# A change to a kernel

A Trainium2 kernel in raw Bass. Each change is traced through the code before it is run; then its result is given, and at the end why.

## The inputs

From the reference program:

~~~python
kernel_name = 'mk_prb_d2_jaxref_r8_3534d8'
~~~

The reference program's inputs, by name, type and shape:

~~~text
L0_attn_inputs: float32 [8, 1024, 128]
L0_attn_key_param_tokens: float32 [512, 128]
L0_attn_value_param_tokens: float32 [512, 128]
L0_ffn_norm_scale: float32 [128]
L0_ffn_wg: float32 [128, 16]
L0_ffn_bg: float32 [16]
L0_ffn_w1: float32 [16, 128, 256]
L0_ffn_b1: float32 [16, 256]
L0_ffn_w2: float32 [16, 128, 128]
L0_ffn_b2: float32 [16, 128]
L1_attn_Wq: float32 [128, 128]
L1_attn_Wk: float32 [128, 128]
L1_attn_Wv: float32 [128, 128]
L1_attn_Wb: float32 [128, 4]
L1_attn_conv_q_w: float32 [128, 1, 4]
L1_attn_conv_k_w: float32 [128, 1, 4]
L1_attn_conv_v_w: float32 [128, 1, 4]
L1_attn_rms_w: float32 [32]
L1_attn_Wo: float32 [128, 128]
L1_ffn_w_gate: float32 [352, 128]
L1_ffn_w_up: float32 [352, 128]
L1_ffn_w_down: float32 [128, 352]
~~~

## The kernel

This version passes the check below. Parts that the changes do not touch are left out, as marked.

~~~python
import math
from contextlib import ExitStack
import numpy as np
import concourse.bass as bass
from concourse import mybir
F32 = mybir.dt.float32
F32R = mybir.dt.float32r
BF16 = mybir.dt.bfloat16
I32 = mybir.dt.int32
ALU = mybir.AluOpType
ACT = mybir.ActivationFunctionType
AX = mybir.AxisListType.X
P = 128
BATCH, SEQ, DIM = 8, 1024, 128
TOKENS = BATCH * SEQ
TILE = 512
SUBS = TILE // P
TILES = TOKENS // TILE
NSUB = TOKENS // P
PARAMS = 512
PC = PARAMS // P
EXPERTS, TOPK = 16, 4
# ... lines 23 to 41 left out
    def step(self, ins):
        self.n += 1
        ins.then_inc(self.sem, 1)
        self.eng.wait_ge(self.sem, self.base + self.n)
def wait_free(eng, sem, t, per_tile, depth=2):
    if isinstance(t, int) and t < depth:
# ... lines 48 to 51 left out
def wait_sent(eng, sems, t, u, per_tile):
    if isinstance(t, int) and t < 2:
        return
    eng.wait_ge(sems[u], (t // 2) * per_tile)
def wait_before_product(pe, passed, sem, value):
    pe.wait_ge(sem, value)
    pe.sem_inc(passed, 1)
def sweep(eng, tiles, stages, straight_steps=0):
    most = max(lag for lag, _ in stages)
    first = max(most + 2 + (most % 2), straight_steps)
    def straight(s):
        for lag, stage in stages:
            if 0 <= s - lag < tiles:
                stage(s - lag, (s - lag) % 2)
    for s in range(first):
        straight(s)
    with eng.Fori(first // 2, tiles // 2) as i:
        for u in range(2):
            for lag, stage in stages:
                stage(2 * i + (u - lag), (u - lag) % 2)
    for s in range(tiles, tiles + most):
        straight(s)
def written_out(tiles, stages):
    most = max(lag for lag, _ in stages)
    for s in range(tiles + most):
        for lag, stage in stages:
            if 0 <= s - lag < tiles:
                stage(s - lag, (s - lag) % 2)
FP4_STEPS = 8
def fp4(eng, chain, x, out, inv, scale, tmp, groups):
# ... lines 82 to 84 left out
    chain.step(eng.tensor_reduce(scale, v(x), AX, ALU.max, apply_absolute_value=True))
# ... lines 86 to 91 left out
    chain.step(eng.tensor_tensor(out, out, tmp, ALU.subtract))
# ... lines 93 to 96 left out
    chain.step(eng.tensor_reduce(scale, v(x), AX, ALU.max, apply_absolute_value=True))
# ... lines 98 to 101 left out
def fp4_round(eng, chain, x, over, neg_scale, groups):
    v = x.rearrange("p (g k) -> p g k", k=FP4)
    chain.step(eng.scalar_tensor_tensor(x, over, FP4_SHIFT * FP4_ONE, x, ALU.add, ALU.add))
    chain.step(eng.scalar_tensor_tensor(x, over, FP4_SHIFT * FP4_ONE, x, ALU.add, ALU.subtract))
    return eng.tensor_tensor(v, v, neg_scale.unsqueeze(2).to_broadcast([neg_scale.shape[0], groups, FP4]), ALU.mult)
def tile_of(ap, t, u):
    half = slice(GROUPS // 2 * u, GROUPS // 2 * u + GROUPS // 2)
    return ap[half, :, bass.ds(t // 2 * GROUP, GROUP)].rearrange("g p t -> p g t")
# ... lines 110 to 113 left out
def two_blocks_kernel(nc, x, key, value, norm_scale, wg, bg, w1, b1, w2, b2,
                      Wq, Wk, Wv, Wb, conv_q, conv_k, conv_v, rms_w, Wo, w_gate, w_up, w_down, out):
    with ExitStack() as ctx:
        def keep(name, shape, dt=F32):
            return ctx.enter_context(nc.sbuf_tensor(name, shape, dt))
# ... lines 119 to 147 left out
        kept = dict(
# ... lines 149 to 154 left out
            gate=scratch("gate_scratch", [EXPERTS, TOKENS]),
        )
        early = ctx.enter_context(ExitStack())
        def first(name, shape, dt=F32):
            return early.enter_context(nc.sbuf_tensor(name, shape, dt))
        w.update(
            keyT=first("keyT", [P, PARAMS]),
            value=first("value", [P, PC, DIM]),
            gram_wg=first("gram_wg", [P, DIM + EXPERTS]),
            bg=first("bg_rows", [P, EXPERTS]),
            w1_raw=first("w1_raw", [P, EXPERTS, 2 * DIM]),
            scale_col=first("scale_col", [P, 1]),
            w2=first("w2s", [P, EXPERTS, DIM]),
            b1=first("b1s", [P, 2, EXPERTS]),
            b2=first("b2s", [EXPERTS, DIM]),
        )
        with ExitStack() as front:
            f = dict(
                xmT=front.enter_context(nc.sbuf_tensor("xmT", [P, TOKENS], F32)),
                gate=kept["gate"],
            )
            with ExitStack() as raw:
                def until_experts(name, shape, dt=F32):
                    return raw.enter_context(nc.sbuf_tensor(name, shape, dt))
# ... lines 179 to 184 left out
                setup_pass(nc, w, x, key, value, norm_scale, wg, bg, w1, b1, w2, b2,
                           Wq, Wk, Wv, Wb, conv_q, conv_k, conv_v, rms_w, Wo, w_gate, w_up, w_down)
                f.update(
                    xsT=until_experts("xsT", [P, TOKENS]),
                    logits=until_experts("logits", [P, NSUB, EXPERTS]),
# ... lines 190 to 198 left out
def setup_pass(nc, w, x, key, value, norm_scale, wg, bg, w1, b1, w2, b2,
               Wq, Wk, Wv, Wb, conv_q, conv_k, conv_v, rms_w, Wo, w_gate, w_up, w_down):
    with ExitStack() as ctx:
        def sb(name, shape, dt=F32):
            return ctx.enter_context(nc.sbuf_tensor(name, shape, dt))
# ... lines 204 to 207 left out
        b1_raw = sb("b1_raw", [EXPERTS, 2 * DIM])
        scale_col, rms_col, w1_raw = w["scale_col"], w["rms_col"], w["w1_raw"]
        wo_raw, gu_raw, down_raw = w["wo_raw"], w["gu_raw"], w["down_raw"]
        wg_raw = sb("wg_raw", [P, EXPERTS])
# ... lines 212 to 228 left out
        def _(block):
            @block.sync
            def _(sp):
# ... lines 232 to 234 left out
                sp.dma_start(w["value"][:, :, :], value.rearrange("(c p) d -> p c d", p=P)).then_inc(w["late"], 16)
                sp.dma_start(w1_raw[:, :, :], w1.rearrange("e h f -> h e f")).then_inc(w["late"], 16)
                sp.dma_start(w["w2"][:, :, :], w2.rearrange("e i h -> i e h")).then_inc(w["late"], 16)
# ... lines 238 to 289 left out
            def _(dve):
# ... lines 291 to 315 left out
                dve.tensor_copy(w["keyT"][:, :], ps[0][:, :]).then_inc(taken, 1)
# ... lines 317 to 319 left out
                dve.tensor_copy(w["b1"][:, 0, :], ps[2][:, 0:EXPERTS]).then_inc(taken, 1)
                dve.tensor_scalar(w["b1"][:, 1, :], ps[2][:, EXPERTS:2 * EXPERTS], 1.0, None,
# ... lines 322 to 325 left out
            def _(pe):
# ... lines 327 to 337 left out
                for s in range(2):
                    mm = pe.transpose(ps[2][:, EXPERTS * s:EXPERTS * s + EXPERTS], b1_split[:, s, :],
                                      ident[0:EXPERTS, 0:EXPERTS])
# ... lines 341 to 346 left out
def variance(dve, chain, st, mean, var, diff, tmp):
# ... lines 348 to 350 left out
    chain.step(dve.tensor_tensor(diff[:, :], me, mo, ALU.subtract))
    chain.step(dve.scalar_tensor_tensor(out=diff[:, :], in0=diff[:, :], scalar=0.25, in1=diff[:, :], op0=ALU.mult,
                                        op1=ALU.mult))
    chain.step(dve.tensor_tensor(tmp[:, :], m2e, m2o, ALU.add))
    chain.step(dve.scalar_tensor_tensor(out=var[:, :], in0=tmp[:, :], scalar=1.0 / DIM, in1=diff[:, :],
                                        op0=ALU.mult, op1=ALU.add))
# ... lines 357 to 372 left out
def turn_pass(nc, w, f):
    with ExitStack() as ctx:
        def sb(name, shape, dt=F32):
            return ctx.enter_context(nc.sbuf_tensor(name, shape, dt))
# ... lines 377 to 383 left out
        lg = [sb(f"lg{i}", [P, SUBS, EXPERTS]) for i in range(2)]
# ... lines 385 to 409 left out
        def _(block):
            @block.vector
            def _(dve):
# ... lines 413 to 441 left out
                def centre(t, u):
# ... lines 443 to 445 left out
                    for j in range(SUBS):
                        col = SUBS * t + j
                        dve.tensor_scalar(xm[u][:, j, :], acc[:, bass.ds(col, 1), :].rearrange("p a d -> p (a d)"),
                                          w["mean"][:, bass.ds(col, 1)], w["rr"][:, bass.ds(col, 1)],
                                          ALU.subtract, ALU.mult).then_inc(xm_ready, 1)
                def norms(t, u):
# ... lines 452 to 455 left out
                    z = zl[:, :, 0:2 * (DIM + EXPERTS)].rearrange("p a (b k) -> p a b k", b=2)
                    for a in range(2):
# ... lines 458 to 460 left out
                        dve.tensor_tensor(lg[u][:, 2 * a:2 * a + 2, :], z[:, a, :, DIM:],
                                          w["bg"][:, :].unsqueeze(1).to_broadcast([P, 2, EXPERTS]),
# ... lines 463 to 468 left out
                    dve.tensor_copy(f["logits"][:, bass.ds(SUBS * t, SUBS), :], lg[u][:, :, :]).then_inc(lg_done, 1)
                    chain.step(dve.tensor_copy(f["top"][:, bass.ds(SUBS * t, SUBS), :], top[u][:, :, :]))
# ... lines 471 to 476 left out
                def add(t, u):
# ... lines 478 to 482 left out
                    row = acc[:, bass.ds(SUBS * tile, SUBS), :]
# ... lines 484 to 504 left out
            def _(act):
                def keep_m(t, u):
                    act.wait_ge(m_turned, t + 1)
                    act.activation(f["xmT"][:, bass.ds(TILE * t, TILE)], tr[u][:, :], ACT.Copy).then_inc(m_kept, 1)
                def static_copy(t, u):
                    act.wait_ge(m_turned, t + 1)
                    wait_free(act, z_ready, t, 1)
                    act.activation(mT[u][:, :], tr[u][:, :], ACT.Copy).then_inc(m_static, 1)
                def residual(t, u):
# ... lines 514 to 516 left out
                    for j in range(SUBS):
                        col = SUBS * t + j
                        row = acc[:, bass.ds(col, 1), :].rearrange("p a d -> p (a d)")
                        act.activation(row, row, ACT.Identity, scale=one_rs[:, bass.ds(col, 1)],
                                       bias=nmean[:, bass.ds(col, 1)]).then_inc(acc_done, 1)
                def keep_s(t, u):
                    act.wait_ge(s_turned, t + 1)
                    act.activation(f["xsT"][:, bass.ds(TILE * t, TILE)], trs[:, :], ACT.Copy).then_inc(s_kept, 1)
# ... lines 525 to 538 left out
            def _(pe):
# ... lines 540 to 546 left out
                def project_z(t, u):
                    pe.wait_ge(m_static, t + 1)
                    wait_free(pe, z_read, t, 4, depth=1)
                    n = DIM + EXPERTS
# ... lines 551 to 560 left out
                def score(t):
# ... lines 562 to 565 left out
                    for c in range(PC):
                        if c >= 2 or not (t < 2):
                            pe.wait_ge(gelued, tile * PC + c - 1)
                        pe.matmul(ps_w[c % 2][:, :], w["keyT"][:, P * c:P * c + P],
                                  f["xsT"][:, bass.ds(TILE * tile, TILE)], start=True, stop=True).then_inc(scored, 1)
                def mix(t):
# ... lines 572 to 575 left out
                    for j in range(SUBS):
                        for c in range(PC):
                            mm = pe.matmul(ps_o[:, j, :], gel[:, c, P * j:P * j + P], w["value"][:, c, :],
# ... lines 579 to 585 left out
def tokens_pass(nc, w, f):
    with ExitStack() as ctx:
        def sb(name, shape, dt=F32):
            return ctx.enter_context(nc.sbuf_tensor(name, shape, dt))
        def sem(name):
            return ctx.enter_context(nc.semaphore(name))
        gel = [sb(f"gel{i}", [P, PC, TILE]) for i in range(2)]
        full = [P, NSUB, EXPERTS]
        above, ties, cum, cum2 = sb("above", full), sb("ties", full), sb("cum", full), sb("cum2", full)
        room = sb("room", [P, NSUB])
        gateT = [sb(f"gateT{i}", [EXPERTS, TILE]) for i in range(2)]
        ps_w = [ctx.enter_context(nc.psum_tensor(f"tok_w{i}", [P, TILE], F32)) for i in range(4)]
        ps_o = [ctx.enter_context(nc.psum_tensor(f"tok_o{i}", [P, SUBS, DIM], F32)) for i in range(2)]
        ps_g = ctx.enter_context(nc.psum_tensor("tok_g", [EXPERTS, TILE], F32))
# ... lines 600 to 621 left out
        def _(block):
            @block.vector
            def _(dve):
# ... lines 625 to 632 left out
                def count_ties():
                    a, b = ties, cum
                    for k in range(4):
                        d = 1 << k
                        dve.tensor_tensor(b[:, :, d:], a[:, :, d:], a[:, :, 0:EXPERTS - d], ALU.add)\
# ... lines 638 to 641 left out
                def choose():
# ... lines 643 to 646 left out
                    dve.tensor_tensor(cum[:, :, :], logits[:, :, :], spread(top[:, :, 0]), ALU.subtract)\
# ... lines 648 to 718 left out
            def _(pe):
                def score(n):
                    tile = EARLY + n
                    for c in range(PC):
                        if n >= 1:
                            pe.wait_ge(gelued, (n - 1) * PC + c + 1)
                        pe.matmul(ps_w[c][:, :], w["keyT"][:, P * c:P * c + P],
# ... lines 726 to 737 left out
                            mm = pe.transpose(ps_f[0:n, P * c:P * c + P], down_q[:, at:at + n], w["ident"][:, :])
                    mm.then_inc(w_turned, 1)
                def turn_gates(tile):
                    if tile == 0:
                        pe.wait_ge(parted, 1)
                    else:
                        pe.wait_ge(g_kept, tile)
                    for j in range(SUBS):
                        mm = pe.transpose(ps_g[:, P * j:P * j + P], cum2[:, SUBS * tile + j, :], w["ident"][:, :])
                    mm.then_inc(g_turned, 1)
                def mix(n):
                    pe.wait_ge(gelued, (n + 1) * PC)
                    if n >= 2:
                        pe.wait_ge(added, n - 1)
                    for j in range(SUBS):
                        for c in range(PC):
                            mm = pe.matmul(ps_o[n % 2][:, j, :], gel[n % 2][:, c, P * j:P * j + P], w["value"][:, c, :],
                                           start=(c == 0), stop=(c == PC - 1))
                    mm.then_inc(mixed, 1)
                for s in range(ROUNDS):
                    if s < MIXED_HERE:
                        score(s)
                    for tile in gate_tiles(s)[:1]:
                        turn_gates(tile)
                    if 0 <= s - 1 < MIXED_HERE:
                        mix(s - 1)
                    for tile in gate_tiles(s)[1:]:
                        turn_gates(tile)
                    turn_weights(s)
            @block.sync
            def _(sp):
                for tile in range(TILES):
                    sp.wait_ge(g_kept, tile + 1)
                    sp.dma_start(f["gate"][:, TILE * tile:TILE * tile + TILE], gateT[tile % 2][:, :])\
# ... lines 772 to 790 stand in the diff
        x_lo = [sb(f"x_lo{i}", [P, TILE], F32R) for i in range(2)]
        w1_hi_ready, w1_lo_ready = sem("w1_hi_ready"), sem("w1_lo_ready")
        x_hi_ready, x_lo_ready = sem("x_hi_ready"), sem("x_lo_ready")
# ... lines 794 to 801 stand in the diff
        up_a, up_b, biased = sem("up_a"), sem("up_b"), sem("biased")
        b_copied, b_cut, a_glu = sem("b_copied"), sem("b_cut"), sem("a_glu")
        multiplied, weighted, down, added = sem("multiplied"), sem("weighted"), sem("down"), sem("moe_added")
        counted = sem("moe_counted")
        weights_hi, weights_lo = sem("weights_hi"), sem("weights_lo")
        stats_chain, stats_ready = sem("stats2_chain"), sem("stats2_ready")
# ... lines 808 to 816 stand in the diff
                return w["wb"][:], w["wb_hi"][:], w["wb_lo"][:]
            return w["conv"][:, n, :, :], w["conv_hi"][:, n, :, :], w["conv_lo"][:, n, :, :]
        def before(t, e, k):
            if e >= k:
                return t, e - k
            return None if isinstance(t, int) and t == 0 else (t - 1, e - k + E)
        def tiles(step, tail, eng):
            def tile(t, u, more=True):
                for e in range(E):
                    step(t, u, e, more)
            tile(0, 0)
            tile(1, 1)
            with eng.Fori(1, TILES // 2 - 1) as i:
                for u in range(2):
                    tile(2 * i + u, u)
            tile(TILES - 2, 0)
            tile(TILES - 1, 1, False)
            tail()
        @nc_block(nc)
        def _(block):
            @block.sync
            def _(sp):
                def step(t, parity, e, more):
                    n, cols = t * E + e, bass.ds(TILE * t, TILE)
                    if e == 0:
                        wait_free(sp, biased, t, 1)
                        sp.dma_start(gates[parity][:, :], f["gate"][:, cols]).then_inc(gates_loaded[parity], 16)
                    if before(t, e, 4):
                        sp.wait_ge(weighted, n - 3)
                    sp.dma_start(gate_row[e % 4][:, :], f["gate"][e:e + 1, cols].to_broadcast([P, TILE]))\
                      .then_inc(row_loaded[e % 4], 16)
# ... lines 848 to 853 stand in the diff
            def _(pe):
                def up(t, parity, e):
                    u = e % 2
                    hi, lo = x_hi[parity][:, :], x_lo[parity][:, :]
                    if e == 0:
                        pe.wait_ge(x_lo_ready, t + 1)
                    def product(bank, s):
                        pe.matmul(bank[:, :], w1_hi[:, e, s, :], hi, start=True, stop=False)
                        pe.matmul(bank[:, :], w1_hi[:, e, s, :], lo, start=False, stop=False)
                        return pe.matmul(bank[:, :], w1_lo[:, e, s, :], hi, start=False, stop=True)
                    if isinstance(t, int) and t == 0:
                        pe.wait_ge(w1_lo_ready, e + 1)
                    if before(t, e, 2):
                        pe.wait_ge(a_glu, t * E + e - 1)
                    product(ps_a[u], 0).then_inc(up_a, 1)
                    if before(t, e, 2):
                        pe.wait_ge(b_copied, t * E + e - 1)
# ... lines 871 to 888 stand in the diff
                              skip_group_check=True).then_inc(down_split, 1)
                def bias(t, parity):
                    wait_landed(pe, gates_loaded, t, parity, 16)
                    pe.matmul(ps_y[parity].rearrange("p j d -> p (j d)"), w["b2"][:, :], gates[parity][:, :],
                              start=False, stop=False, skip_group_check=True).then_inc(biased, 1)
                def turn_y(t, parity):
                    pe.wait_ge(y_copied, t + 1)
                    for j in range(SUBS):
                        mm = pe.transpose(ps_y[parity][:, j, :], yT[:, P * j:P * j + P], w["ident"][:, :])
# ... lines 898 to 913 stand in the diff
            @block.scalar
            def _(act):
# ... lines 916 to 929 stand in the diff
                    act.activation(x_hi[parity][:, :], f["xmT"][:, bass.ds(TILE * t, TILE)], ACT.Copy)\
                       .then_inc(x_hi_ready, 1)
                def step(t, parity, e, more):
                    u = e % 2
                    n = t * E + e
                    if isinstance(t, int) and t == 0 and e + 2 < E:
# ... lines 936 to 949 stand in the diff
                    if before(t, e, 2):
                        act.wait_ge(multiplied, n - 1)
                    act.activation(b_raw[u][:, :], ps_b[u][:, :], ACT.Identity, bias=w["b1"][:, 1, e:e + 1])\
                       .then_inc(b_copied, 1)
                    if e == 5 and not (isinstance(t, int) and t == 0):
                        copy_y(t - 1, 1 - parity)
                    if isinstance(t, int) and t == 1 and e in SPLIT_AT:
# ... lines 957 to 971 stand in the diff
                split(1)
                tiles(step, tail, act)
            @block.vector
            def _(dve):
                def cut_b(t, e):
                    u, n = e % 2, t * E + e
                    dve.wait_ge(b_copied, n + 1)
                    dve.tensor_scalar(b_raw[u][:, :], b_raw[u][:, :], 1.0 + LIMIT, 1.0 - LIMIT, ALU.min,
                                      ALU.max).then_inc(b_cut, 1)
                def multiply(t, e):
                    u, n = e % 2, t * E + e
                    dve.wait_ge(a_glu, n + 1)
                    dve.wait_ge(b_cut, n + 1)
                    a = glu_a[e % 4][:, :]
                    dve.scalar_tensor_tensor(a, a, GLU_LIMIT, b_raw[u][:, :], ALU.min, ALU.mult)\
                       .then_inc(multiplied, 1)
                def weigh(t, e):
                    u, n = e % 2, t * E + e
                    dve.wait_ge(multiplied, n + 1)
                    dve.wait_ge(row_loaded[e % 4], 16 * (4 * t + e // 4 + 1))
                    a = glu_a[e % 4][:, :]
                    dve.tensor_tensor(a, a, gate_row[e % 4][:, :], ALU.mult).then_inc(weighted, 1)
                def add(t, parity):
                    dve.wait_ge(y_turned, t + 1)
                    row = acc[:, bass.ds(SUBS * t, SUBS), :]
                    dve.tensor_tensor(row, row, ps_y[parity][:, :, :], ALU.add).then_inc(added, 1)
                def split(e):
                    dve.wait_ge(w1_hi_ready, e + 1)
# ... lines 1000 to 1022 stand in the diff
                        at = bass.ds(SUBS * t + j, 1)
                        dve.bn_stats(w["st"][:, at, :].rearrange("p a k -> p (a k)"),
                                     acc[:, at, :].rearrange("p a k -> p (a k)")).then_inc(counted, 1)
                def step(t, parity, e, more):
                    if isinstance(t, int) and t == 0 and e + 2 < E:
# ... lines 1028 to 1042 stand in the diff
                    if isinstance(t, int) and t == 1 and e - 1 in SPLIT_AT:
                        whole, hi, lo = weights(SPLIT_AT[e - 1])
                        dve.wait_ge(weights_hi, SPLIT_AT[e - 1] + 1)
                        dve.tensor_tensor(lo, whole, hi, ALU.subtract).then_inc(weights_lo, 1)
                    if isinstance(t, int) and t == TILES - 1 and e == 12:
                        dve.wait_ge(counted, SUBS * t)
                        second_stats(dve, Chain(dve, stats_chain, 0), w, slice(0, SUBS * t)).then_inc(stats_ready, 1)
                def tail():
                    cut_b(TILES - 1, E - 1)
# ... lines 1052 to 1064 stand in the diff
def project_pass(nc, w, kept):
    with ExitStack() as ctx:
        def sb(name, shape, dt=F32):
            return ctx.enter_context(nc.sbuf_tensor(name, shape, dt))
        def sem(name):
            return ctx.enter_context(nc.semaphore(name))
        HIST = TAPS - 1
        NT = TILE // CH
        xn = [sb(f"xn{i}", [P, SUBS, DIM]) for i in range(2)]
        xq = [sb(f"xq{i}", [P, SUBS, DIM]) for i in range(2)]
        q_size, q_over, minus_c = sb("q_size", [P, TILE]), sb("q_over", [P, TILE]), sb("q_minus_c", [P, 1])
        half = sb("half", [P, 1])
        QG = TILE // FP4
        q_scale, q_inv = sb("q_scale", [P, QG]), sb("q_inv", [P, QG])
        nT_hi = [sb(f"nT_hi{i}", [P, HIST + TILE], F32R) for i in range(2)]
        nT_lo = [sb(f"nT_lo{i}", [P, HIST + TILE], F32R) for i in range(2)]
        nT_lo_ready = sem("nT_lo_ready")
        qT = [sb(f"qT{i}", [P, TILE]) for i in range(2)]
        silu_k, silu_v = [sb(f"silu_k{i}", [P, TILE]) for i in range(2)], [sb(f"silu_v{i}", [P, TILE]) for i in range(2)]
        tanh_b, beta = [sb(f"tanh_b{i}", [P, TILE]) for i in range(2)], [sb(f"beta{i}", [P, TILE]) for i in range(2)]
        q_rows = sb("q_rows", [P, TILE])
        k_rows = [sb(f"k_rows{i}", [P, TILE]) for i in range(2)]
        sq = [sb(f"sq{k}", [P, TILE]) for k in range(2)]
        n2, inv = sb("n2", [P, NT]), sb("inv_n", [P, NT])
        k_out = [sb(f"k_out{i}", [P, TILE]) for i in range(2)]
        kb_out, q_out = [sb(f"kb_out{i}", [P, TILE]) for i in range(2)], [sb(f"q_out{i}", [P, TILE]) for i in range(2)]
        v_out = [sb(f"v_out{i}", [P, TILE]) for i in range(2)]
        ps_n = ctx.enter_context(nc.psum_tensor("prj_n", [P, TILE], F32))
        ps_q = ctx.enter_context(nc.psum_tensor("prj_q", [P, TILE], F32))
        ps_k = [ctx.enter_context(nc.psum_tensor(f"prj_{i}", [P, TILE], F32)) for i in range(4)]
        stats_chain, stats_ready = sem("stats3_chain"), sem("stats3_ready")
        stats_rooted, stats_shifted = sem("stats3_rooted"), sem("stats3_shifted")
        quant_chain, round_chain, head_chain = sem("quant_chain"), sem("round_chain"), sem("head_chain")
        xq_scaled, q_sized, q_over_ready = sem("xq_scaled"), sem("q_sized"), sem("q_over_ready")
# ... lines 1099 to 1109 left out
        def _(block):
# ... lines 1111 to 1123 left out
            def _(dve):
# ... lines 1125 to 1127 left out
                def quant_max(t, u):
                    dve.wait_ge(xn_ready, (t + 1) * SUBS)
                    if not (isinstance(t, int) and t == 0):
# ... lines 1131 to 1153 left out
                def quant_subtract(t, u):
                    dve.wait_ge(round_chain, 2 * t + 1)
                    x = xq[u][:, :, :].rearrange(flat)
                    dve.scalar_tensor_tensor(x, q_over[:, :], FP4_SHIFT * FP4_ONE, x, ALU.add, ALU.subtract)\
# ... lines 1158 to 1163 left out
                def heads_turn(t, u):
                    wait_sent(dve, stored, t, u, 64)
                    dve.wait_ge(squashed, 4 * t + 4)
                    if not (isinstance(t, int) and t == 0):
# ... lines 1168 to 1179 left out
                def sum_q(t, u):
                    dve.wait_ge(squared, 2 * t + 2)
                    dve.tensor_reduce(w["q_norm2"][:, bass.ds(t, 1), :].rearrange("p a n -> p (a n)"), sums(1),
# ... lines 1183 to 1194 left out
                def lower_n(t, u):
                    dve.wait_ge(nT_ready, t + 1)
                    wait_free(dve, convolved, t, 4)
                    dve.tensor_tensor(nT_lo[u][:, HIST:], ps_n[:, :], nT_hi[u][:, HIST:], ALU.subtract)\
# ... lines 1199 to 1203 left out
            def _(act):
                for part in (nT_hi[0], nT_lo[0]):
                    act.activation(part[:, 0:HIST], w["ident"][:, 0:HIST], ACT.Copy, scale=0.0).then_inc(no_past, 1)
                def normalise(t, u):
                    if isinstance(t, int) and t == 2:
# ... lines 1209 to 1211 left out
                    for j in range(SUBS):
                        at = bass.ds(SUBS * t + j, 1)
# ... lines 1214 to 1219 left out
                def size(t, u):
                    act.wait_ge(xq_scaled, t + 1)
                    if not (isinstance(t, int) and t == 0):
# ... lines 1223 to 1228 left out
                def keep_n(t, u):
                    act.wait_ge(n_turned, t + 1)
                    wait_free(act, convolved, t, 4)
                    act.activation(nT_hi[u][:, HIST:], ps_n[:, :], ACT.Copy).then_inc(nT_ready, 1)
# ... lines 1233 to 1248 left out
                def keep_past(t, u):
                    if u == 0:
                        act.wait_ge(nT_lo_ready, t + 1)
                        if not (isinstance(t, int) and t == 0):
                            act.wait_ge(convolved, 4 * t)
                        for part in (nT_hi, nT_lo):
                            act.activation(part[1][:, 0:HIST], part[0][:, TILE:], ACT.Copy).then_inc(past, 1)
                def keep_q(t, u):
                    act.wait_ge(q_turned, t + 1)
                    wait_sent(act, q_stored, t, u, 16)
                    act.activation(qT[u][:, :], ps_q[:, :], ACT.Copy).then_inc(qT_ready, 1)
# ... lines 1260 to 1263 left out
            def _(pe):
                def turn(t, u):
                    pe.wait_ge(xn_ready, (t + 1) * SUBS)
                    if not (isinstance(t, int) and t == 0):
# ... lines 1268 to 1271 left out
                def turn_q(t, u):
                    pe.wait_ge(xq_ready, t + 1)
                    if not (isinstance(t, int) and t == 0):
# ... lines 1275 to 1278 left out
                def product(bank, hi, lo, u, j, start, stop):
                    pe.matmul(bank[:, :], hi, nT_hi[u][:, j:j + TILE], start=start, stop=False)
                    pe.matmul(bank[:, :], hi, nT_lo[u][:, j:j + TILE], start=False, stop=False)
                    return pe.matmul(bank[:, :], lo, nT_hi[u][:, j:j + TILE], start=False, stop=stop)
                def convolve(t, u, which):
# ... lines 1284 to 1288 left out
                    for k in which:
                        if not (isinstance(t, int) and t == 0):
# ... lines 1291 to 1295 left out
                def betas(t, u):
                    if not (isinstance(t, int) and t == 0):
# ... lines 1298 to 1304 left out
            def _(sp):
                def store_q(t, u):
                    sp.wait_ge(qT_ready, t + 1)
                    sp.dma_start(kept["xq"][:, bass.ds(TILE * t, TILE)], qT[u][:, :]).then_inc(q_stored[u], 16)
# ... lines 1309 to 1324 left out
def delta_pass(nc, w, kept):
    with ExitStack() as ctx:
        def sb(name, shape, dt=F32):
            return ctx.enter_context(nc.sbuf_tensor(name, shape, dt))
        def sem(name):
            return ctx.enter_context(nc.semaphore(name))
        def ps(name, shape):
            return ctx.enter_context(nc.psum_tensor(name, shape, F32))
# ... lines 1333 to 1344 left out
        S = [sb(f"S{h}", [P, HB, HD]) for h in range(2)]
# ... lines 1346 to 1363 left out
        HALF = 11
# ... lines 1365 to 1373 left out
        def _(block):
# ... lines 1375 to 1479 left out
            def _(act):
                def set_eye(g):
                    if g >= 2:
                        act.wait_ge(t_ready, g - 1)
                    act.activation(tinv[g % 2][:, :, :], eye[:, :, :], ACT.Copy).then_inc(eyed, 1)
                def copy_gram(g, quarters):
                    if quarters[0] == 0 and g >= 1:
                        act.wait_ge(l_turned, g)
                    for quarter in quarters:
                        act.wait_ge(grammed, QUARTERS * g + quarter + 1)
                        act.activation(lt[:, :, 8 * quarter:8 * quarter + 8].rearrange("p c n -> p n c"),
                                       ps_g[quarter % 2][:, :, 0, :], ACT.Copy).then_inc(lt_copied, 1)
                def scan(g):
# ... lines 1493 to 1496 left out
                    for c in range(CG):
# ... lines 1498 to 1500 left out
                        for h in range(2):
# ... lines 1502 to 1504 left out
                            act.activation(mid[h][:, :, :], ps_m[h][:, :, :], ACT.Copy).then_inc(mid_ready, 1)
                        for h in range(2):
                            act.wait_ge(s_added, at[h] + 1)
                            chunks = o_buf[g % 2][:, :, :].rearrange("p (b c) t -> p b c t", c=CG)
                            act.activation(chunks[:, HB * h:HB * h + HB, c, :], ps_s[h][:, :, 32:64], ACT.Copy)\
# ... lines 1510 to 1523 left out
            def _(dve):
# ... lines 1525 to 1545 left out
                def subtract(g, j):
                    m = j + 1
                    dve.wait_ge(solve[g % 2], SOLVE * (g // 2) + 2 * j + 1)
                    dve.tensor_tensor(tinv[g % 2][:, m:, 0:m], tinv[g % 2][:, m:, 0:m], prod[g % 2][:, m:, 0:m],
                                      ALU.subtract).then_inc(solve[g % 2], 1)
                def eliminate(*columns):
                    for g, j in columns:
                        multiply(g, j)
                    for g, j in columns:
                        subtract(g, j)
# ... lines 1556 to 1561 left out
                def residue(g, c, h):
# ... lines 1563 to 1570 left out
                    dve.tensor_tensor(rT[h][:, :, :], v, ps_s[h][:, :, 0:32], ALU.subtract).then_inc(rt_ready, 1)
# ... lines 1572 to 1586 left out
                def scan(g):
                    late, soon = g + 1, g + 2
                    alone = iter(range(HALF, CH - 1))
                    beside = iter(range(HALF))
# ... lines 1591 to 1616 left out
                for j in range(HALF):
                    eliminate((0, QUARTERS + j), (1, j))
                for j in range(QUARTERS + HALF, CH - 1):
# ... lines 1620 to 1623 left out
def finish_pass(nc, w, kept, out):
    with ExitStack() as ctx:
        def sb(name, shape, dt=F32):
            return ctx.enter_context(nc.sbuf_tensor(name, shape, dt))
        def sem(name):
            return ctx.enter_context(nc.semaphore(name))
        def ps(name, shape):
            return ctx.enter_context(nc.psum_tensor(name, shape, F32))
# ... lines 1632 to 1656 left out
        down, final, stored = sem("ffn_down"), sem("final"), [sem(f"fin_stored{i}") for i in range(2)]
# ... lines 1658 to 1664 left out
        def _(block):
# ... lines 1666 to 1673 left out
            def _(sp):
                def load(t, u):
                    cols = bass.ds(TILE * t, TILE)
# ... lines 1677 to 1680 left out
                def store(t, u):
                    sp.wait_ge(final, t + 1)
                    sp.dma_start(out.rearrange("b s d -> (b s) d").rearrange("(j p) d -> p j d", p=P)
                                 [:, bass.ds(SUBS * t, SUBS), :], result[u][:, :, :]).then_inc(stored[u], 16)
# ... lines 1685 to 1688 left out
            def _(pe):
                def up_proj(t, u, subtiles):
                    wait_landed(pe, x_loaded, t, u, 16)
                    for j in subtiles:
                        for a, read, done in ((0, silued, gate_up), (1, up_copied, up)):
                            if not (isinstance(t, int) and t == 0 and j < 2):
# ... lines 1695 to 1697 left out
                def turn_h(t, u):
                    pe.wait_ge(h_ready, 2 * (t + 1))
                    if not (isinstance(t, int) and t == 0):
# ... lines 1701 to 1706 left out
                def project(t, u):
                    pe.wait_ge(o_ready, t + 1)
                    pe.wait_ge(h_copied, 3 * (t + 1))
                    if not (isinstance(t, int) and t == 0):
                        pe.wait_ge(final, t)
                    for j in range(SUBS):
                        pe.matmul(ps_f[:, j, :], w["ident"][:, :],
                                  acc[:, bass.ds(SUBS * t + j, 1), :].rearrange("p a d -> p (a d)"),
# ... lines 1715 to 1719 left out
                    mm.then_inc(down, 1)
# ... lines 1721 to 1723 left out
            def _(act):
                def silu(t, u, subtiles):
                    wait_free(act, joined, t, 1)
                    for j in subtiles:
# ... lines 1728 to 1730 left out
                        act.activation(lifted[u][:, j, :], ps_u[1][j % 2][:, 0:FFN], ACT.Copy).then_inc(up_copied, 1)
# ... lines 1732 to 1734 left out
                def copy_h(t, u):
                    for c, (at, n) in enumerate(FCH):
                        act.wait_ge(h_turned, 3 * t + c + 1)
                        if c == 0 and not (isinstance(t, int) and t == 0):
                            act.wait_ge(down, t)
                        act.activation(hT[c][0:n, :], ps_h[c][0:n, :], ACT.Copy).then_inc(h_copied, 1)
                def size_h(t, u):
                    for h in range(2):
                        act.wait_ge(h_scaled, 2 * t + h + 1)
                        if not (isinstance(t, int) and t == 0):
# ... lines 1745 to 1749 left out
                def finish(t, u):
                    act.wait_ge(down, t + 1)
                    wait_sent(act, stored, t, u, 16)
                    act.activation(result[u][:, :, :], ps_f[:, :, :], ACT.Copy).then_inc(final, 1)
# ... lines 1754 to 1757 left out
            def _(dve):
                def turn_o(t, u):
                    wait_landed(dve, o_loaded, t, u, 16)
                    if not (isinstance(t, int) and t == 0):
# ... lines 1762 to 1768 left out
                def mean_o(t, u):
                    dve.wait_ge(o_chain, 3 * t + 1)
                    dve.scalar_tensor_tensor(m2[:, :], w["q_norm2"][:, bass.ds(t, 1), :].rearrange("p a n -> p (a n)"),
# ... lines 1772 to 1777 left out
                def back_o(t, u):
                    dve.wait_ge(o_chain, 3 * t + 3)
                    wait_free(dve, down, t, 1)
# ... lines 1781 to 1790 left out
                def max_h(t, u):
                    dve.wait_ge(joined, t + 1)
                    if not (isinstance(t, int) and t == 0):
# ... lines 1794 to 1819 left out
                def subtract_h(h):
                    def stage(t, u):
                        dve.wait_ge(round_chain, 4 * t + 1 + h)
                        x = half(hid[u], h)
                        dve.scalar_tensor_tensor(x, half(over, h), FP4_SHIFT * FP4_ONE, x, ALU.add, ALU.subtract)\
# ... lines 1825 to 1854 left out
~~~

## The check

Each version is built for the chip and then run in the instruction-level simulator with its race detector on. The run must end, and the outputs must be finite and agree with the reference within bounds. A version can fail by a data race, a semaphore race, a deadlock, NaN or inf, wrong values, a read of memory that it has not written, or a refusal by the build. The simulator fills memory that was never written with NaN and refuses most reads of bytes that still belong to an earlier tile.

## Change 1, to the kernel above

~~~diff
--- before.py
+++ after.py
@@ -772,19 +772,20 @@
                       .then_inc(g_stored[tile % 2], 16)
                 for u in range(2):
                     sp.wait_ge(g_stored[u], 16 * TILES // 2)
+SPLIT = EXPERTS - EXPERTS // 4
 def experts_pass(nc, w, f):
     with ExitStack() as ctx:
         def sb(name, shape, dt=F32):
             return ctx.enter_context(nc.sbuf_tensor(name, shape, dt))
         def sem(name):
             return ctx.enter_context(nc.semaphore(name))
-        b_raw = [sb(f"b_raw{i}", [P, TILE]) for i in range(2)]
+        b_raw = [w["keyT"], sb("b_raw1", [P, TILE])]
         glu_a = [sb(f"glu_a{i}", [P, TILE]) for i in range(4)]
         w1_hi = sb("w1_hi", [P, EXPERTS, 2, DIM], F32R)
         w1_lo = sb("w1_lo", [P, EXPERTS, 2, DIM], F32R)
         gate_row = [sb(f"gate_row{i}", [P, TILE]) for i in range(4)]
         gates = [sb(f"gates{i}", [EXPERTS, TILE]) for i in range(2)]
-        yT = sb("yT", [P, TILE])
+        yT = w["value"][:, :, :].rearrange("p c d -> p (c d)")
         row_loaded, gates_loaded = [sem(f"row_loaded{i}") for i in range(4)], [sem(f"gates_loaded{i}") for i in range(2)]
         y_copied, y_turned = sem("y_copied"), sem("y_turned")
         x_hi = [sb(f"x_hi{i}", [P, TILE], F32R) for i in range(2)]
@@ -794,8 +795,8 @@
         ps_a = [ctx.enter_context(nc.psum_tensor(f"moe_a{i}", [P, TILE], F32)) for i in range(2)]
         ps_b = [ctx.enter_context(nc.psum_tensor(f"moe_b{i}", [P, TILE], F32)) for i in range(2)]
         ps_y = [ctx.enter_context(nc.psum_tensor(f"moe_y{i}", [P, SUBS, DIM], F32)) for i in range(2)]
-        w2_hi, w2_lo = sb("w2_hi", [P, EXPERTS // 2, DIM], F32R), sb("w2_lo", [P, EXPERTS // 2, DIM], F32R)
-        a_hi, a_lo = [sb(f"a_hi{i}", [P, TILE], F32R) for i in range(2)], [sb(f"a_lo{i}", [P, TILE], F32R) for i in range(2)]
+        w2_hi, w2_lo = sb("w2_hi", [P, SPLIT, DIM], F32R), sb("w2_lo", [P, SPLIT, DIM], F32R)
+        a_hi, a_lo = [sb(f"a_hi{i}", [P, TILE], F32R) for i in range(3)], [sb(f"a_lo{i}", [P, TILE], F32R) for i in range(2)]
         w2_hi_ready, w2_lo_ready = sem("w2_hi_ready"), sem("w2_lo_ready")
         a_hi_ready, a_lo_ready = sem("a_hi_ready"), sem("a_lo_ready")
         down_split = sem("down_split")
@@ -808,9 +809,15 @@
         stats_rooted, stats_shifted = sem("stats2_rooted"), sem("stats2_shifted")
         acc = w["acc"]
         E = EXPERTS
-        HALF = E // 2
-        def even_of(t, e):
-            return t * HALF + e // 2
+        SINGLE = E - SPLIT
+        def single(e):
+            return e % 4 == 0
+        def split_of(e):
+            return e - e // 4 - 1
+        def singles_until(t, e):
+            return t * SINGLE + e // 4
+        def splits_until(t, e):
+            return t * SPLIT + split_of(e)
         SPLIT_AT = {2: 0, 7: 1, 11: 2, 14: 3}
         def weights(n):
             if n == 3:
@@ -848,6 +855,17 @@
                 tiles(step, lambda: None, sp)
             @block.gpsimd
             def _(pool):
+                def split_tile(t, parity):
+                    if not (isinstance(t, int) and t < 2):
+                        pool.wait_ge(up_b, (t - 1) * E)
+                    pool.wait_ge(x_hi_ready, t + 1)
+                    pool.tensor_tensor(x_lo[parity][:, :], f["xmT"][:, bass.ds(TILE * t, TILE)], x_hi[parity][:, :],
+                                       ALU.subtract).then_inc(x_lo_ready, 1)
+                def step(t, parity, e, more):
+                    if e == 11 and more:
+                        split_tile(t + 1, 1 - parity)
+                split_tile(0, 0)
+                tiles(step, lambda: None, pool)
                 second_scale(pool, w, slice(0, SUBS * (TILES - 1)), stats_ready, stats_rooted, stats_shifted, 1)
                 pool.wait_ge(stats_shifted, 1)
             @block.tensor
@@ -871,18 +889,18 @@
                     product(ps_b[u], 1).then_inc(up_b, 1)
                 def down_proj(t, parity, e):
                     bank = ps_y[parity].rearrange("p j d -> p (j d)")
-                    if e % 2 == 0:
+                    if single(e):
                         pe.wait_ge(weighted, t * E + e + 1)
                         if e == 0 and not (isinstance(t, int) and t < 2):
                             pe.wait_ge(added, t - 1)
                         pe.matmul(bank, w["w2"][:, e, :], glu_a[e % 4][:, :], start=(e == 0), stop=False,
                                   skip_group_check=True).then_inc(down, 1)
                         return
-                    i = e // 2
+                    i = split_of(e)
                     if isinstance(t, int) and t == 0:
                         pe.wait_ge(w2_lo_ready, i + 1)
-                    pe.wait_ge(a_lo_ready, even_of(t, e) + 1)
-                    hi, lo = a_hi[i % 2][:, :], a_lo[i % 2][:, :]
+                    pe.wait_ge(a_lo_ready, splits_until(t, e) + 1)
+                    hi, lo = a_hi[i % 3][:, :], a_lo[i % 2][:, :]
                     pe.matmul(bank, w2_hi[:, i, :], hi, start=False, stop=False, skip_group_check=True)
                     pe.matmul(bank, w2_hi[:, i, :], lo, start=False, stop=False, skip_group_check=True)
                     pe.matmul(bank, w2_lo[:, i, :], hi, start=False, stop=(e == E - 1),
@@ -898,16 +916,16 @@
                     mm.then_inc(y_turned, 1)
                 def step(t, parity, e, more):
                     up(t, parity, e)
-                    lag = 3 if e % 2 else 5
-                    if before(t, e, lag):
-                        tile, expert = before(t, e, lag)
-                        down_proj(tile, parity if e >= lag else 1 - parity, expert)
+                    for lag in (5, 3):
+                        if before(t, e, lag) and single((e - lag) % E) == (lag == 3):
+                            tile, expert = before(t, e, lag)
+                            down_proj(tile, parity if e >= lag else 1 - parity, expert)
                     if e == 6 and not (isinstance(t, int) and t == 0):
                         turn_y(t - 1, 1 - parity)
                     if e == 9:
                         bias(t, parity)
                 def tail():
-                    for e in (E - 5, E - 2, E - 3, E - 1):
+                    for e in (E - 5, E - 3, E - 2, E - 1):
                         down_proj(TILES - 1, 1, e)
                     turn_y(TILES - 1, 1)
                 tiles(step, tail, pe)
@@ -916,14 +934,14 @@
                 def split(e):
                     act.activation(w1_hi[:, e, :, :], w["w1_raw"][:, e, :].rearrange("p (i s) -> p s i", s=2), ACT.Copy,
                                    scale=w["scale_col"][:, 0:1]).then_inc(w1_hi_ready, 1)
-                    if e % 2:
-                        act.activation(w2_hi[:, e // 2, :], w["w2"][:, e, :], ACT.Copy).then_inc(w2_hi_ready, 1)
+                    if not single(e):
+                        act.activation(w2_hi[:, split_of(e), :], w["w2"][:, e, :], ACT.Copy).then_inc(w2_hi_ready, 1)
                 def split_a(t, e):
-                    i, n = e // 2, even_of(t, e)
+                    i, n = split_of(e), splits_until(t, e)
                     act.wait_ge(weighted, t * E + e + 1)
-                    if before(t, e, 4):
-                        act.wait_ge(down_split, n - 1)
-                    act.activation(a_hi[i % 2][:, :], glu_a[e % 4][:, :], ACT.Copy).then_inc(a_hi_ready, 1)
+                    if before(t, e, 5):
+                        act.wait_ge(down_split, n - 2)
+                    act.activation(a_hi[i % 3][:, :], glu_a[e % 4][:, :], ACT.Copy).then_inc(a_hi_ready, 1)
                 def split_tile(t, parity):
                     if not (isinstance(t, int) and t < 2):
                         act.wait_ge(up_b, (t - 1) * E)
@@ -936,14 +954,15 @@
                         split(e + 2)
                     if e == 9 and more:
                         split_tile(t + 1, 1 - parity)
-                    if e % 2 == 0 and before(t, e, 3):
+                    if not single((e - 3) % E) and before(t, e, 3):
                         split_a(*before(t, e, 3))
                     act.wait_ge(up_a, n + 1)
                     if before(t, e, 4):
-                        if e % 2 == 0:
-                            act.wait_ge(down, even_of(t, e) - 1)
+                        if single(e):
+                            act.wait_ge(down, singles_until(t, e))
                         else:
-                            act.wait_ge(a_lo_ready, even_of(t, e) - 1)
+                            tile, expert = before(t, e, 4)
+                            act.wait_ge(a_lo_ready, splits_until(tile, expert) + 1)
                     act.activation(glu_a[e % 4][:, :], ps_a[u][:, :], ACT.Gelu_apprx_sigmoid,
                                    bias=w["b1"][:, 0, e:e + 1]).then_inc(a_glu, 1)
                     act.wait_ge(up_b, n + 1)
@@ -957,15 +976,15 @@
                         whole, hi, _ = weights(SPLIT_AT[e])
                         act.activation(hi, whole, ACT.Copy).then_inc(weights_hi, 1)
                 def copy_y(t, parity):
-                    act.wait_ge(down, (t + 1) * HALF)
-                    act.wait_ge(down_split, (t + 1) * HALF)
+                    act.wait_ge(down, (t + 1) * SINGLE)
+                    act.wait_ge(down_split, (t + 1) * SPLIT)
                     if not (isinstance(t, int) and t == 0):
                         act.wait_ge(y_turned, t)
                     act.activation(yT[:, :], ps_y[parity][:, :, :].rearrange("p j d -> p (j d)"), ACT.Copy)\
                        .then_inc(y_copied, 1)
                 def tail():
-                    split_a(TILES - 1, E - 3)
-                    split_a(TILES - 1, E - 1)
+                    for e in (E - 3, E - 2, E - 1):
+                        split_a(TILES - 1, e)
                     copy_y(TILES - 1, 1)
                 split_tile(0, 0)
                 split(0)
@@ -1000,23 +1019,18 @@
                     dve.scalar_tensor_tensor(w1_lo[:, e, :, :], w["w1_raw"][:, e, :].rearrange("p (i s) -> p s i", s=2),
                                              w["scale_col"][:, 0:1], w1_hi[:, e, :, :], ALU.mult, ALU.subtract)\
                        .then_inc(w1_lo_ready, 1)
-                    if e % 2:
-                        dve.wait_ge(w2_hi_ready, e // 2 + 1)
-                        dve.tensor_tensor(w2_lo[:, e // 2, :], w["w2"][:, e, :], w2_hi[:, e // 2, :], ALU.subtract)\
+                    if not single(e):
+                        i = split_of(e)
+                        dve.wait_ge(w2_hi_ready, i + 1)
+                        dve.tensor_tensor(w2_lo[:, i, :], w["w2"][:, e, :], w2_hi[:, i, :], ALU.subtract)\
                            .then_inc(w2_lo_ready, 1)
                 def split_a(t, e):
-                    i, n = e // 2, even_of(t, e)
+                    i, n = split_of(e), splits_until(t, e)
                     dve.wait_ge(a_hi_ready, n + 1)
                     if before(t, e, 4):
                         dve.wait_ge(down_split, n - 1)
-                    dve.tensor_tensor(a_lo[i % 2][:, :], glu_a[e % 4][:, :], a_hi[i % 2][:, :], ALU.subtract)\
+                    dve.tensor_tensor(a_lo[i % 2][:, :], glu_a[e % 4][:, :], a_hi[i % 3][:, :], ALU.subtract)\
                        .then_inc(a_lo_ready, 1)
-                def split_tile(t, parity):
-                    if not (isinstance(t, int) and t < 2):
-                        dve.wait_ge(up_b, (t - 1) * E)
-                    dve.wait_ge(x_hi_ready, t + 1)
-                    dve.tensor_tensor(x_lo[parity][:, :], f["xmT"][:, bass.ds(TILE * t, TILE)], x_hi[parity][:, :],
-                                      ALU.subtract).then_inc(x_lo_ready, 1)
                 def count(t):
                     dve.wait_ge(added, t + 1)
                     for j in range(SUBS):
@@ -1028,15 +1042,13 @@
                         split(e + 2)
                     if e == 10 and not (isinstance(t, int) and t == 0):
                         count(t - 1)
-                    if e == 11 and more:
-                        split_tile(t + 1, 1 - parity)
                     if before(t, e, 1):
                         cut_b(*before(t, e, 1))
                     if before(t, e, 2):
                         weigh(*before(t, e, 2))
                     if before(t, e, 1):
                         multiply(*before(t, e, 1))
-                    if e % 2 == 0 and before(t, e, 3):
+                    if not single((e - 3) % E) and before(t, e, 3):
                         split_a(*before(t, e, 3))
                     if e == 8 and not (isinstance(t, int) and t == 0):
                         add(t - 1, 1 - parity)
@@ -1052,13 +1064,12 @@
                     weigh(TILES - 1, E - 2)
                     multiply(TILES - 1, E - 1)
                     weigh(TILES - 1, E - 1)
-                    split_a(TILES - 1, E - 3)
-                    split_a(TILES - 1, E - 1)
+                    for e in (E - 3, E - 2, E - 1):
+                        split_a(TILES - 1, e)
                     add(TILES - 1, 1)
                     count(TILES - 1)
                     dve.wait_ge(counted, NSUB)
                     dve.wait_ge(weights_lo, 4)
-                split_tile(0, 0)
                 split(0)
                 split(1)
                 tiles(step, tail, dve)
~~~

### Trace

1. The hunks, in order.
- `SPLIT = EXPERTS - EXPERTS // 4` is 12. `b_raw[0]` becomes `w["keyT"]`, and `yT` becomes a view of `w["value"]`.
- `w2_hi` and `w2_lo` grow from 8 to 12 slots. `a_hi` goes from 2 to 3 buffers; `a_lo` stays at 2.
- Index helpers: `single`, `split_of`, `singles_until`, `splits_until`.
- gpsimd gains `split_tile`, which writes `x_lo` and increments `x_lo_ready`.
- tensor: `down_proj` uses the new indices and `a_hi[i % 3]`; the lags and the tail change.
- scalar: `split`, `split_a`, the `glu_a` reuse waits, the `copy_y` counts and the tail change.
- vector: `split` and `split_a` change, `split_tile` leaves, the tail changes.

2. Aliases. `keyT` is [P, 512] F32 and `b_raw` is used as [P, TILE] with TILE 512, so the shapes match. `value` is [P, 4, 128], and "p c d -> p (c d)" gives 512 columns. Each is overwritten before it is read here: `b_raw[u]` by the `ACT.Identity` activation, `yT` by `copy_y`. Within the printed lines, their last other readers are the matmuls of earlier passes. Both tensors sit in `early`, with `w2` and `b2`, which this pass also reads. What `nc_block` does at its end is left out. Space changes by +4096 (w2) +2048 (a_hi) -4096 (b_raw, yT) bytes, a net 2 KiB per partition; the total cannot be formed.

3. Helpers. Singles are 0, 4, 8, 12. `split_of` maps 1,2,3→0,1,2; 5,6,7→3,4,5; 9,10,11→6,7,8; 13,14,15→9,10,11. Twelve divides by both 3 and 2, so the slot rotation carries across tiles.

4. gpsimd `split_tile`. The operands are `xmT`, `x_hi` and `x_lo`, all SBUF; the Trainium skill's PSUM page bars GpSimd only from PSUM. For t=2, `pool.wait_ge(up_b, (t - 1) * E)` asks for 16, which covers tile 0's products on `x_lo[0]`. `x_hi_ready >= t + 1` orders the input, and PE waits `x_lo_ready >= t + 1` at e=0. The former vector copy used the same counts, so the move loses no wait.

5. PE order for a tile: step 3 takes expert 0; 6 takes 1; 7 takes 2 then 4; 8 takes 3; 10 takes 5; 11 takes 6 then 8; 12 takes 7; 14 takes 9; 15 takes 10 then 12. The next tile's steps 0, 2, 3, 4 take 11, 13, 14, 15. The tail takes 11, 13, 14, 15. All sixteen appear once, and the splits run in index order, which `down_split` counting needs. In each tile's bank, expert 0 with `start=True` comes first and the bias at step 9 accumulates. `copy_y` waits for 4(t+1) and 12(t+1); expert 15 is issued at PE step 4, before ACT's e=5 needs it.

6. ACT's reuse of `glu_a[e % 4]`. At e=4, t=0, `down >= singles_until` is 1, so expert 0's matmul is done. At e=5 the wait is `a_lo_ready >= splits_until(0,1) + 1` = 1, so expert 1's last read is done. At e=0, t=1 the wait is `down >= 4`, which covers expert 12. These hold.

7. ACT's reuse of `a_hi`. Split n overwrites split n-3's slot, so n >= 3 needs `down_split >= n - 2`. At t=0, `before(t, e, 5)` is first true at e=5, where n=3 and the wait is 1. Experts 1, 2, 3 have n=0,1,2 and fresh slots. The three-buffer ring is guarded from its first reuse.

8. Vector's reuse of `a_lo`. Does the first reuse have a wait? The lines are `if before(t, e, 4):` / `dve.wait_ge(down_split, n - 1)` / `dve.tensor_tensor(a_lo[i % 2][:, :], ...)`. At t=0:
- e=1: i=0, slot 0, no wait needed.
- e=2: i=1, slot 1, no wait needed.
- e=3: i=2, slot 0 again. The needed wait is `down_split >= 1`, but `before(0, 3, 4)` has e < k and t an int equal to 0, so it returns None. No wait is emitted.
- e=5: i=3, n=3, wait 2; guarded.

The old numbering made e=5 the third split, so the threshold 4 was right then. It now lets expert 3 through.

9. Could another chain order that write after PE's read? PE reads `a_lo[0]` for expert 1 in `pe.matmul(bank, w2_hi[:, i, :], lo, ...)` at step 6, after `up(0, 0, 6)`. Vector writes `a_lo[0]` for expert 3 in its own step 6. Its waits before that:
- `a_hi_ready >= 3`: ACT's `split_a(0, 3)` in ACT step 6, which waits only `weighted >= 4`.
- `b_copied >= 6`: ACT step 5, which waited `up_b >= 6`, that is PE step 5's products, and `a_lo_ready >= 1`.
- `a_glu >= 6`, `row_loaded`, `w1_hi_ready >= 9` and `w2_hi_ready`: none depends on PE step 6.
- ACT's `down >= 1` at e=4 reaches back only to PE step 3.

The first `down_split` increment follows PE step 6's third matmul, and no wait before the write asks for it. So after `up_b` reaches 6, PE may still be in the six matmuls of `up(6)` while ACT and vector go on to overwrite `a_lo[0]`. In the other direction PE waits only `a_lo_ready >= 1`. The two accesses are unordered on tile 0. If the write lands first, expert 1 also gets expert 3's low part, a small numerical error only.

10. Later tiles. At t=1, e=3, `before(1, 3, 4)` is a tuple, n=14, and the wait is 13, so expert 1 of that tile is done. The hole exists only once. In the t=0 part, e=6 and e=7 wait for 3 and 4, which suffice.

11. Deadlock. Vector step 6 in a later tile waits for PE step 6's expert 1, whose `a_lo` came at vector step 4; PE step 6 needs `a_glu` and `b_copied` only from ACT step 4. Vector step 10 for expert 7 (n=5 in tile 0) waits for 4, which is expert 5 at PE step 10; that needs ACT step 8. Vector step 2 for expert 15 waits for expert 13 at PE step 2. No cycle appears. The tails also advance: expert 15's `a_lo` waits for expert 13, issued second in PE's tail.

12. Weighing. The counts, the aliases, the pool move and the PE order hold as far as the printed lines show. The certain fault is the missing `down_split` wait for expert 3 of tile 0, since no chain of semaphores orders vector's write of `a_lo[0]` against PE's read of it. The forecast is that the race detector reports this write-after-read race first.

Verdict before the run: it fails with a data race (chance of passing: 4 in 100).

### Result

The version failed with a data race.

~~~text
RaceCondition: Single-core race (core 0)
WRITE(a_lo0) without proper synchronization with prior op READ(a_lo0) which is PE instruction #640, but this WRITE is only synchronized with PE instructions through #632.
Prior Instruction I-2703 :  PE Matmult out=[dt.float32@moe_y0_set:[[512, 128], [1, 512]]] in=[dt.float32r@a_lo0_set:[[512, 128], [1, 512]], dt.float32r@w2_hi_set:[[1536, 128], [1, 128]]] start_tensor_calc=False stop_tensor_calc=False tile_size=(128, 128) tile_position=(0, 0) 
Current Instruction I-5086 : DVE TensorTensor wait:S[a_hi_ready]>=3 out=[dt.float32r@a_lo0_set:[[512, 128], [1, 512]]] in=[dt.float32@glu_a3_set:[[512, 128], [1, 512]], dt.float32r@a_hi2_set:[[512, 128], [1, 512]]] op=AluOpType.subtract  update:S[a_lo_ready]++1
~~~

## Trying a fix

Steps 8 and 9 found this: `a_lo0` is expert 3's write in tile 0 (`a_hi_ready` >= 3, `glu_a3`, `a_hi2`); PE #640 is expert 1's `w2_hi` product, beyond #632. The repair must wait `down_split` >= 1 there; threshold 3 in vector's `split_a` supplies it. ACT's threshold 5 is right.

~~~diff
--- before.py
+++ after.py
@@ -1028,5 +1028,5 @@
                     i, n = split_of(e), splits_until(t, e)
                     dve.wait_ge(a_hi_ready, n + 1)
-                    if before(t, e, 4):
+                    if before(t, e, 3):
                         dve.wait_ge(down_split, n - 1)
                     dve.tensor_tensor(a_lo[i % 2][:, :], glu_a[e % 4][:, :], a_hi[i % 3][:, :], ALU.subtract)\
~~~

Expert 3 has n=2, so its write now waits for `down_split` >= 1, which follows expert 1's last read; experts 1 and 2 still need no wait. The new wait at vector step 6 needs PE step 6, whose `a_lo`, `a_glu` and `b_copied` inputs come from step 4, so no deadlock appears. A second fault in the aliases, the pool copy or the left-out lines could still show, but the printed counts hold. Chance of passing: 88 in 100.

The patched version passed the check.

The run confirms that the patched version passes; it was not run on a chip. The patch cures the fault: threshold 3 differs from 4 only for expert 3 of tile 0, and `down_split >= n - 1`, which is 1 here, is the wait that later reuses already make. It gives up the overlap of that one low-part subtraction with PE's matmuls for expert 1. ACT's guard stayed unchanged, and the printed lines show no other place to mend.

## Why change 1 failed

Two `a_lo` buffers require `down_split >= n - 1` once n is 2, so the guard must open at the expert that is split 2. Before the change only odd experts were split: e=3 was split 1 in a fresh buffer and e=5 was the first reuse, which `before(t, e, 4)` let through to its wait. A chip is exposed too: the Trainium skill's architecture page calls unsynchronized concurrent access to the same memory a real hazard.

The trace in hindsight. The forecast was right. Step 8 decided it by testing `before(0, 3, 4)` against the new split index; step 9 showed that no semaphore chain covers the read, as the message confirms.

Step 9 has two false phrases. "follows PE step 6's third matmul": the increment rides on expert 1's third matmul, the ninth of that step, after six in `up`. "expert 1 also gets expert 3's low part": a completed overwrite replaces expert 1's own low part, so that part is lost; the size of the error was not run.

Step 2's last readers of `keyT` and `value` rest partly on left-out lines. The patched version keeps both aliases and the gpsimd `split_tile`, so those doubts are settled for the check only. The trace named no second fault, and the run showed none.

To carry over. When a change alters which experts use a rotating buffer, recompute the first reuse from the new buffer index and test that a guard written as a threshold on the expert number still emits its wait there, unless another chain of waits orders that reuse after the last read.
